# A change to a kernel

A Trainium2 kernel in raw Bass. Each change is traced through the code before it is run; then its result is given, and at the end why.

## The inputs

From the reference program:

~~~python
kernel_name = 'mk_xattn_seq_d4_seqx_r8_6295c4'
~~~

The reference program's inputs, by name, type and shape:

~~~text
x: float32 [4, 256, 512]
ctx_4096: float32 [4, 64, 512]
fside_BxSxS_0: float32 [4, 256, 256]
mask_BxS2_ik0: int32 [4, 64]
L0_xattn_lora_B: float32 [8, 512, 64]
L0_xattn_router_W: float32 [8, 512]
L0_xattn_router_b: float32 [8]
L1_xattn_Wq: float32 [512, 512]
L1_xattn_bq: float32 [512]
L1_xattn_Wk: float32 [512, 512]
L1_xattn_bk: float32 [512]
L1_xattn_Wv: float32 [512, 512]
L1_xattn_bv: float32 [512]
L1_xattn_Wo: float32 [512, 512]
L1_xattn_bo: float32 [512]
L1_xattn_ln_g: float32 [512]
L1_xattn_ln_b: float32 [512]
~~~

## The kernel

This version passes the check below. Parts that the changes do not touch are left out, as marked.

~~~python
from contextlib import ExitStack
import concourse.bass as bass
from concourse import mybir
ALU = mybir.AluOpType
ACT = mybir.ActivationFunctionType
F32 = mybir.dt.float32
F32R = mybir.dt.float32r
BF16 = mybir.dt.bfloat16
I32 = mybir.dt.int32
U32 = mybir.dt.uint32
AX_X = mybir.AxisListType.X
P = 128
B, S, H = 4, 256, 512
V = 64
NH, HD = 32, 16
NE, R = 8, 64
KC = H // P
ST = S // P
HC = P // HD
NBLK, LAYERS = 4, 2
UNITS = NBLK * LAYERS
TOPK = 8
SLOPE = 0.01
LORA_SCALE = 32.0 / R
QK_SCALE = HD ** -0.5
MASKED = -1e30
TAKEN = -2.0 ** 127
TAKEN_SCALE = -2.0 ** -119
TAKEN_BIAS = -255.0
NAN_LIMIT = 1e4
LN_EPS = 1e-5
PART = 2 * HD
STACKED = 3 * PART + 4
BANKS = 8
BANK = 512
WARM_UP = 5
POOL_LN = ()
LOADS = "xyz0 ctxT x0 loraB wk xyz1 x1 small wq wv wo"
PE_STEPS = """
mb0:0 dist0_0:7 dist0_1:5 lora0:6 dist0_2:2 dist0_3:4 router0:0 keys:6,7 lora1:2 mixed0:0,1 router1:2 values:4,5
mixed1:2,0 dist1_0:7 adjT0:4,5 ua0:3,6 ub0 uc0 dist1_1:4 dist1_2:5 ua1:1,2 qa0:7,3 qb0 dist1_3:6 ub1 sc0_0:4,5 qc0
uc1 sc0_1:0,1 lora2:6 adjT1:2,3 router2:0 dist2_0:1 sc0_2:4,5 sc0_3:6,7 qa1:3,2 dist2_1:7 qb1 dist2_2:4 shift0:5
dist2_3:1 lora3:6 mixed2:0,3 router3:5 sc1_0:6,7 qc1 ua2:0,4 w0_0:2,3 sc1_1:6,7 ub2 sc1_2:2,3 w0_1:6,7 uc2 w0_2:2,3
w0_3:6,7 at0_0:0,1,5 at0_1 at0_2 at0_3 sc1_3:6,7 qa2:3,2 qb2 shift1:0 mixed3:6,7 norm0:4,5 qc2 sc2_0:0,1 rows0:5,4
oa0 sc2_1:0,1 ob0 w1_0:2,3 oc0 sc2_2:6,7 w1_1:0,1 ua3:5,2 sc2_3:6,7 ub3 uc3 w1_2:6,7 shift2:5 at1_0:0,1,3 at1_1
w1_3:4,5 at1_2 at1_3 rows1:7,4 qa3:2,6 qb3 norm1:0,1 qc3 wa0_0:2,3,0 wb0_0 sc3_0:0,1 wc0_0 wd0_0 oa1 sc3_1:0,1
sc3_2:2,3 ob1 w2_0:0,1 oc1 w2_1:2,3 sc3_3:0,1 ga0_0:7,6 gb0_0 w2_2:2,3 at2_0:0,1,5 at2_1 gc0_0 gd0_0 w2_3:2,3
shift3:7 at2_2 at2_3 rows2:2,7 wa1_0:4,6,1 wb1_0 wc1_0 wd1_0 norm2:0,1 wa0_1:5,3,0 wb0_1 wc0_1 oa2 wd0_1 ob2 oc2
ga1_0:6,0 gb1_0 w3_0:4,5 gc1_0 gd1_0 w3_1:4,5 ga0_1:1,2 gb0_1 gc0_1 w3_2:6,7 at3_0:4,5,3 at3_1 dist3_0:0 w3_3:6,7
gd0_1 at3_2 at3_3 wa1_1:1,6,1 wb1_1 wc1_1 adjT2:4,5 dist3_1:7 wd1_1 wa0_2:3,2,0 wb0_2 wc0_2 norm3:0,1 wd0_2 ga1_1:7,6
gb1_1 gc1_1 gd1_1 ga0_2:2,0 gb0_2 gc0_2 gd0_2 wa2_0:6,1,1 wa1_2:7,3,0 wb1_2 wb2_0 wc1_2 wd1_2 wc2_0 rows3:0,2 oa3 ob3
oc3 ga1_2:6,7 gb1_2 gc1_2 gd1_2 wd2_0 wa0_3:0,4,0 wb0_3 wc0_3 wd0_3 ga2_0:7,5 gb2_0 gc2_0 gd2_0 dist3_2:2 dist3_3:3
wa1_3:6,1,1 wb1_3 wc1_3 ga0_3:5,4 wd1_3 gb0_3 gc0_3 gd0_3 adjT3:2,3 wa3_0:1,7,0 wb3_0 wc3_0 ga1_3:2,5 gb1_3 wd3_0
gc1_3 gd1_3 ga3_0:3,4 gb3_0 gc3_0 wa0_4:0,6,0 gd3_0 wb0_4 wc0_4 wd0_4 wa2_1:3,4,1 wb2_1 wc2_1 wd2_1 ga0_4:7,5 gb0_4
wa3_1:1,3,0 gc0_4 gd0_4 ga2_1:6,2 gb2_1 gc2_1 gd2_1 wb3_1 wc3_1 wd3_1 wa1_4:0,4,1 wb1_4 wc1_4 ga3_1:3,1 gb3_1 wd1_4
gc3_1 gd3_1 wa2_2:5,2,0 wb2_2 wc2_2 wd2_2 ga1_4:1,3 gb1_4 gc1_4 gd1_4 wa3_2:7,6,1 wb3_2 wc3_2 wd3_2 ga2_2:4,0 gb2_2
gc2_2 gd2_2 ga3_2:7,2 gb3_2 gc3_2 gd3_2 wa1_5:4,6,1 wb1_5 wc1_5 wd1_5 wa2_3:0,2,0 wb2_3 wc2_3 ga1_5:3,6 wd2_3 gb1_5
gc1_5 gd1_5 ga2_3:1,0 gb2_3 gc2_3 wa3_3:4,2,1 wb3_3 wc3_3 wd3_3 gd2_3 wa1_6:7,1,0 wb1_6 wc1_6 wd1_6 ga3_3:5,6 gb3_3
gc3_3 gd3_3 wa2_4:0,2,1 wb2_4 wc2_4 wd2_4 ga1_6:1,4 gb1_6 wa3_4:7,5,0 wb3_4 ga2_4:2,3 gc1_6 gd1_6 wc3_4 wd3_4 gb2_4
gc2_4 gd2_4 ga3_4:4,6 gb3_4 gc3_4 gd3_4 wa0_5:0,3,1 wb0_5 wc0_5 wd0_5 wa2_5:2,4,0 wb2_5 wc2_5 ga0_5:1,7 wd2_5 gb0_5
gc0_5 gd0_5 wa3_5:3,5,1 wb3_5 wc3_5 wd3_5 ga2_5:0,7 gb2_5 gc2_5 gd2_5 wa0_6:5,4,0 wb0_6 wc0_6 wd0_6 ga3_5:6,2 gb3_5
gc3_5 gd3_5 wa2_6:3,1,1 wb2_6 wc2_6 wd2_6 ga0_6:2,0 gb0_6 gc0_6 gd0_6 wa3_6:6,4,0 wb3_6 wc3_6 wd3_6 ga2_6:7,5 gb2_6
gc2_6 gd2_6 ga3_6:1,0 wa0_7:3,4,0 wb0_7 wc0_7 wd0_7 gb3_6 gc3_6 gd3_6 wa2_7:5,7,1 wb2_7 wc2_7 wd2_7 ga0_7:2,0 gb0_7
gc0_7 ga2_7:3,4 gb2_7 gc2_7 gd2_7 wa3_7:5,6,1 wb3_7 wc3_7 wd3_7 wa1_7:2,3,0 wb1_7 wc1_7 wd1_7 ga3_7:1,5 gb3_7 gd0_7
gc3_7 gd3_7 ga1_7:3,7 gb1_7 gc1_7 gd1_7
"""
ACT_STEPS = """
sq0 low0 rE0 lbh wqh low1 mh0_0 rE1 mh0_1 kh kb0 sq1 woh mh1_0 adjC0 xh0_0 mh1_1 xh0_1 sq2 qh0_0 xb0_0 qf0_0 qh0_1
xb0_1 qf0_1 xh1_0 low2 adjC1 xh1_1 rE2 kb1 qh1_0 sh0 qf1_0 xb1_1 low3 mh2_0 mh2_1 vb0 qh1_1 qf1_1 rE3 xb1_0 ex0_0
ex0_1 ex0_2 ex0_3 xh2_0 xh2_1 kb2 ac0_0 ac0_1 qh2_0 sh1 ah0_0 qh2_1 ah0_1 xb2_0 qf2_0 mh3_1 qf2_1 xb2_1 mh3_0 vb1
ex1_0 dev0 ex1_1 kb3 sh2 ex1_2 xh3_0 ex1_3 xh3_1 fh ph0_0 ac1_1 ac1_0 vb2 qf3_0 qh3_0 ph0_1 qf3_1 ah1_0 qh3_1 xb3_0
uh0_0 uh0_1 ah1_1 ex2_0 ex2_1 dev1 sq3 ex2_2 ph1_1 ex2_3 sh3 ph1_0 xb3_1 ph0_3 ph0_2 ac2_1 ac2_0 uh1_1 ah2_0 vb3
uh0_2 ah2_1 uh1_0 uh0_3 ex3_0 dev2 ex3_1 ex3_2 ph1_3 ph1_2 ph0_4 ex3_3 ac3_0 ac3_1 ph0_5 uh1_2 uh1_3 uh0_4 ph2_0
ah3_0 uh0_5 ph2_1 ah3_1 ph1_4 ph1_5 uh1_5 ph0_6 uh1_4 uh2_0 adjC2 ph0_7 uh2_1 dev3 ph1_7 uh0_7 ph1_6 uh0_6 uh1_7
ph3_0 uh1_6 ph3_1 adjC3 uh3_0 ph2_2 ph0_9 uh3_1 ph0_8 ph2_3 uh0_8 ph3_2 uh0_9 uh2_2 ph1_8 ph3_3 uh2_3 ph1_9 uh3_3
uh3_2 ph2_4 uh1_9 uh1_8 ph2_5 uh2_5 ph3_5 ph3_4 ph1_10 uh2_4 uh3_4 uh3_5 ph1_11 ph2_6 ph0_10 ph2_7 ph0_11 uh1_11
uh1_10 uh2_7 uh2_6 ph3_7 ph3_6 ph1_12 ph1_13 uh3_6 ph2_8 uh3_7 uh1_12 uh1_13 ph2_9 ph3_8 uh2_8 ph3_9 uh2_9 uh3_8
uh3_9 ph2_11 ph2_10 ph1_15 uh0_10 uh0_11 ph3_10 ph3_11 uh2_10 uh2_11 ph0_12 ph0_13 uh3_10 uh3_11 ph2_13 uh0_12 uh0_13
ph2_12 uh2_13 ph3_13 uh2_12 ph3_12 ph0_15 uh3_12 ph0_14 uh3_13 ph2_15 ph2_14 ph1_14 uh0_14 uh0_15 uh2_14 ph3_15
uh2_15 ph3_14 uh3_14 uh3_15 uh1_15 uh1_14
"""
DVE_STEPS = """
mr fa a_ready fm init near0_0 rA0 near0_1 near0_3 near0_2 rB0 rA1 mk ml0_0 rB1 kl vr ml0_1 near1_0 ml1_0 raw0_0
nan0_0 raw0_1 xl0_0 nan0_1 ml1_1 xl0_1 near1_1 near1_2 near1_3 raw1_0 mx0_0 nan1_0 raw1_1 mx0_1 xl1_0 nan1_1 rA2
mx0_3 xl1_1 mx0_2 near2_0 rB2 near2_1 sl0 near2_2 ml2_0 mx1_0 ml2_1 rA3 near2_3 rB3 mx1_1 raw2_0 mx1_2 nan2_0 raw2_1
nan2_1 xl2_0 xl2_1 mx1_3 rc0 sl1 dv0_0 dv0_1 al0_0 al0_1 mx2_0 ml3_1 mx2_1 ml3_0 st0_0 ce0_0 st0_1 mx2_2 ce0_1 ln0
mx2_3 raw3_0 nan3_0 sl2 raw3_1 nan3_1 xl3_0 lk0_0:0 xl3_1 rc1 fl lk0_1:2 dv1_1 dv1_0 al1_0 mx3_0 ul0_0 ul0_1 al1_1
mx3_1 mx3_2 st1_0 ce1_0 st1_1 mx3_3 ce1_1 ln1 lk1_1:1 lk1_0:0 pt0_0 lk0_2:3 pt0_1 lk0_3:2 sl3 rc2 dv2_0 dv2_1 al2_0
al2_1 ul1_0 ul0_2 ul1_1 st2_0 st2_1 ce2_0 pt1_0 ul0_3 lk1_2:1 ce2_1 ln2 pt0_2 pt1_1 lk1_3:0 lk0_4:2 pt0_3 lk0_5:3
# ... lines 90 to 102 left out
POOL_STEPS = """
# ... lines 104 to 109 left out
SP_STEPS = """
kst ld_xyz2 ks0 ld_x2 qsh0 qs0 ld_x3 sd0 qsh1 qs1 ks1 sd1 ld_fs qsh2 qs2 sd2 ks2 ld_xyz3 qsh3 sd3 ks3 qs3
"""
def steps_of(text):
    steps = []
    for word in text.split():
        name, _, where = word.partition(":")
        kind = name.rstrip("0123456789_")
        b, _, i = name[len(kind):].partition("_")
        steps.append((kind, int(b or 0), int(i or 0), tuple(int(k) for k in where.split(",") if k)))
    return steps
def xattn_graph_kernel(nc, xT, ctx, ctxT, mask, maskT, fsideT, lora_BT, router_WT, router_b,
                       WqT, bq_cols, WkT, bk_cols, WvT, bv, WoT, bo, ln_g, ln_b, out):
    pe_steps, act_steps, dve_steps, pool_steps, sp_steps = [
        steps_of(text) for text in (PE_STEPS, ACT_STEPS, DVE_STEPS, POOL_STEPS, SP_STEPS)]
    nth, steps_by_kind = {}, {}
    for steps in (pe_steps, act_steps, dve_steps, pool_steps, sp_steps):
        for kind, b, i, _ in steps:
            of_kind = steps_by_kind.setdefault(kind, [])
            nth[kind, b, i] = len(of_kind)
            of_kind.append((b, i))
    banks_of, p_buf, p_holder, u_buf, u_holder, read_before, holder = {}, {}, {}, {}, {}, {}, {}
    for kind, b, i, where in pe_steps:
        if kind == "wa":
            where, (u,) = where[:2], where[2:]
            u_buf[b, i], u_holder[b, i] = u, holder.get(("u", u))
            holder["u", u] = (b, i)
        if where:
            banks_of[kind, b, i] = where
            read_before[kind, b, i] = list(dict.fromkeys(holder[k] for k in where if k in holder))
        for part, k in enumerate(where):
            holder[k] = (kind, b, i, 0 if kind in ("keys", "values", "adjT", "sc", "w") else part)
    for kind, b, i, where in dve_steps:
        if kind == "lk":
# ... lines 144 to 146 left out
    with stack:
        def sb(name, shape, dt=F32, where=stack):
            return where.enter_context(nc.sbuf_tensor(name, shape, dt))
        def sem(name):
            return stack.enter_context(nc.semaphore(name))
        def under(*tensors):
            with ExitStack() as early:
                return [sb(name, shape, dt, early) for name, shape, dt in tensors]
        points = sb("points", [P, B, ST, H])
        adj = sb("adj", [P, B, KC, H], F32R)
        ident = sb("ident", [P, P])
        ident_h = sb("ident_h", [P, P], BF16)
# ... lines 159 to 203 left out
        half_col = sb("half_col", [P, 2])
        top8 = sb("top8", [P, KC, TOPK])
        bq_col = sb("bq_col", [P, KC])
        bk_col = sb("bk_col", [P, KC])
# ... lines 208 to 210 left out
        mask_col = sb("mask_col", [P, B])
        a_router = points[:, 3].rearrange("p t h -> p (t h)")[:, 0:KC * (R + NE)]\
            .rearrange("p (k n) -> p k n", k=KC)
        bv_all = points[:, 2, 0]
        xyz = [xyz_0[:], points[:, 1, 0], xyz_0[:], xyz_0[:]]
        xyz_n = [xyz_n0[:], points[:, 1, 1], xyz_n0[:], xyz_n0[:]]
        att_hi = adj[:, 2, 0:2].rearrange("p m (t s) -> p (m t) s", s=S)
        wo_hi = adj[:, 3]
        x_bo = [points[:, b].rearrange("p t h -> p (t h)").rearrange("p (c s) -> p c s", c=KC) for b in range(B)]
        front = ExitStack()
        def fb(name, shape, dt=F32):
            return sb(name, shape, dt, front)
        loraB_hi = fb("loraB_hi", [P, KC, H], F32R)
        loraB_raw, = under(("loraB_raw", [P, KC, H], F32))
# ... lines 225 to 248 left out
        for b in (0, 1):
            p_hi[b] = sb(f"p_hi{b}", [P, ST * H], F32R)
            p_lo[b] = sb(f"p_lo{b}", [P, ST * H], F32R)
        u_hi = sb("u_hi", [P, 2, KC, S], F32R)
        u_lo = sb("u_lo", [P, 2, KC, S], F32R)
        p_hi[2] = sb("p_hi2", [P, ST * H], F32R)
        p_lo[2] = sb("p_lo2", [P, ST * H], F32R)
        p_hi[3], p_lo[3] = p_hi3, p_lo3
        psum = [stack.enter_context(nc.psum_tensor(f"slot{k}", [P, 2 * BANK], F32)) for k in range(BANKS // 2)]
# ... lines 258 to 292 left out
        logits_ready = sem("logits_ready")
        mix_ready = sem("mix_ready")
        mixT_lo_ready = sem("mixT_lo_ready")
        raw_ready = sem("raw_ready")
        x1_ready = sem("x1_ready")
        x1_lo_ready = sem("x1_lo_ready")
        ctx_filled = sem("ctx_filled")
        k_lo_ready = sem("k_lo_ready")
        v_ready = sem("v_ready")
        near_ready = sem("near_ready")
        max_ready = sem("max_ready")
        shift_lo = sem("shift_lo")
        inv_ready = sem("inv_ready")
        att_ready = sem("att_ready")
        att_lo_ready = sem("att_lo_ready")
        var_ready = sem("var_ready")
        scale_ready = sem("scale_ready")
        centered = sem("centered")
        ln_dve = sem("ln_dve")
        fs_lo_ready = sem("fs_lo_ready")
        p_full_ready = sem("p_full_ready")
        u_lo_ready = sem("u_lo_ready")
        points_ready = sem("points_ready")
        sq_ready = sem("sq_ready")
        low_ready = sem("low_ready")
        lge_ready = sem("lge_ready")
        mixT_hi_ready = sem("mixT_hi_ready")
        x1_hi_ready = sem("x1_hi_ready")
        x_bo_ready = sem("x_bo_ready")
        q_ready = sem("q_ready")
        q_hi_ready = sem("q_hi_ready")
        k_hi_ready = sem("k_hi_ready")
        loraB_hi_ready = sem("loraB_hi_ready")
        wq_hi_ready = sem("wq_hi_ready")
        adj_copied = sem("adj_copied")
        shift_hi = sem("shift_hi")
        v_blk_ready = sem("v_blk_ready")
        prob_ready = sem("prob_ready")
        att_read = sem("att_read")
        att_hi_ready = sem("att_hi_ready")
        wo_hi_ready = sem("wo_hi_ready")
        dev_ready = sem("dev_ready")
        normed = sem("normed")
        fs_hi_ready = sem("fs_hi_ready")
        p_hi_ready = sem("p_hi_ready")
        u_hi_ready = sem("u_hi_ready")
        pool_step = sem("pool_step")
        idents = sem("idents")
        blk_consts = sem("blk_consts")
        k_stack_zero = sem("k_stack_zero")
        k_blk_zero = sem("k_blk_zero")
        rows_set = sem("rows_set")
        loraB_lo_ready = sem("loraB_lo_ready")
        wq_lo_ready = sem("wq_lo_ready")
        wo_lo_ready = sem("wo_lo_ready")
        k_blk_ready = sem("k_blk_ready")
        diag_ready = sem("diag_ready")
        half_ready = sem("half_ready")
        q_lo_ready = sem("q_lo_ready")
        adj_ready = sem("adj_ready")
        ln_pool = sem("ln_pool")
        p_lo_ready = sem("p_lo_ready")
        k_stored = sem("k_stored")
        k_stacked = sem("k_stacked")
        q_hi_stacked = sem("q_hi_stacked")
        q_lo_stacked = sem("q_lo_stacked")
        shift_stacked = sem("shift_stacked")
        stored = sem("stored")
        def after(eng, signal, kind, b=0, i=0, each=1):
            eng.wait_ge(signal, each * (nth[kind, b, i] + 1))
        def loaded(eng, name, count=1):
            eng.wait_ge(loads[name], 16 * count)
        def wait_ln(eng, b):
            if b in POOL_LN:
                after(eng, ln_pool, "pln", b)
            else:
                after(eng, ln_dve, "ln", b)
        def chain(eng, step):
            count = [0]
            def link(ins):
                count[0] += 1
                ins.then_inc(step, 1)
                eng.wait_ge(step, count[0])
            return link
        def flat(x, pattern="p c n -> p (c n)"):
            return x[:].rearrange(pattern)
        def half_of(x, i):
            return x[:, 2 * i:2 * i + 2].rearrange("p c n -> p (c n)")
        def unit(kind, n):
            return steps_by_kind[kind][n]
        def bank(kind, b, i=0, part=0):
            k = banks_of[kind, b, i][part]
            return psum[k // 2][:, (k % 2) * BANK:(k % 2 + 1) * BANK]
        def both_banks(kind, b, i=0):
            return psum[banks_of[kind, b, i][0] // 2]
        k_bounce = [nc.dram_tensor(f"k_{part}_bounce", (KC, P, B, V), F32, kind="Internal").ap()
                    for part in ("hi", "lo")]
        block = stack.enter_context(nc.Block())
        @block.sync
        def _(sp):
            def load(dst, src, name):
                sp.dma_start(dst, src).then_inc(loads[name], 16)
            def chunks(w):
                return w.rearrange("(c p) n -> p c n", p=P)
            def load_x(b):
                src = xT.rearrange("(c p) (b s) -> b p c s", p=P, b=B)[b]
                for c in range(0, KC, 2):
                    load(x_in[b % 2][:, c:c + 2], src[:, c:c + 2], f"x{b}_{c // 2}")
            def load_xyz(b):
                load(xyz[b][0:V, :], ctx[b], f"xyz{b}")
                load(xyz_n[b][0:V, :], ctx[b], f"xyz{b}")
            def load_first(name):
# ... lines 405 to 425 left out
                elif name == "small":
                    load(bk_col[:], bk_cols, "bk")
                    load(bq_col[:], bq_cols, "bq")
                    sp.dma_start(bo_col[:], bo.rearrange("(c p) -> p c", p=P), allow_slow_non_contiguous=True)\
                        .then_inc(loads["bo_col"], 16)
            for name in LOADS.split():
                load_first(name)
            def stack_queries(part, q, signal):
                for j in range(HC // 2):
                    sp.dma_start(q_stack[PART * part:PART * (part + 1), j::HC // 2, :].bitcast(F32),
                                 q[PART * j:PART * (j + 1)].bitcast(F32)).then_inc(signal, 16)
            for kind, b, i, _ in sp_steps:
                if kind == "ld_xyz":
                    after(sp, dist_done, "dist", 2 if b == 3 else 0, 3)
                    load_xyz(b)
                elif kind == "ld_x":
                    after(sp, x1_ready, "nan", b - 2, 0)
                    after(sp, x1_ready, "nan", b - 2, 1)
                    load_x(b)
                elif kind == "kst":
                    for n, (part, ready, count) in enumerate(((kT_hi, k_hi_ready, KC), (kT_lo, k_lo_ready, KC))):
                        sp.wait_ge(ready, count)
                        sp.dma_start(k_bounce[n].rearrange("c p b v -> p c (b v)"), part[:].bitcast(F32))\
                            .then_inc(k_stored, 16)
                elif kind == "ks":
                    if b == 0:
                        sp.wait_ge(k_stored, 32)
                        sp.wait_ge(k_stack_zero, 1)
                    else:
                        after(sp, weights_done, "w", b - 1, KC - 1)
                    for part, which in enumerate((0, 1, 0)):
                        for a in range(2):
                            row = PART * part + HD * a
                            src = k_bounce[which].rearrange("c (j a d) b v -> b a d (c j) v", a=2, d=HD)[b, a]
                            sp.dma_start(k_stack[row:row + HD, :, a, :].bitcast(F32), src).then_inc(k_stacked, 16)
                elif kind == "qsh":
                    after(sp, q_hi_ready, "qh", b, 0, each=2)
                    after(sp, q_hi_ready, "qh", b, 1, each=2)
                    if b >= 1:
                        after(sp, weights_done, "w", b - 1, KC - 1)
                    else:
                        sp.wait_ge(values_done, 1)
                        sp.wait_ge(keys_done, 1)
                    stack_queries(0, q_hi, q_hi_stacked)
                    stack_queries(1, q_hi, q_hi_stacked)
                elif kind == "qs":
                    after(sp, q_lo_ready, "ql", b, 0)
                    after(sp, q_lo_ready, "ql", b, 1)
                    stack_queries(2, q_lo, q_lo_stacked)
                elif kind == "sd":
                    after(sp, shift_hi, "sh", b)
                    after(sp, shift_lo, "sl", b)
                    if b >= 1:
                        after(sp, weights_done, "w", b - 1, KC - 1)
                    sp.dma_start(q_stack[3 * PART:STACKED].bitcast(F32), shiftT[:].bitcast(F32))\
                        .then_inc(shift_stacked, 16)
                elif kind == "ld_fs":
                    after(sp, update_done, "uc", B - 1)
                    load(fs_raw[:], fsideT.rearrange("k (c p) o -> p k c o", p=P), "fs")
            for b, i in steps_by_kind["pt"]:
                if i // 2 == UNITS - 1:
                    after(sp, points_ready, "pt", b, i)
                    sp.dma_start(out[b, P * (i % 2):P * (i % 2 + 1), :], points[:, b, i % 2]).then_inc(stored, 16)
            sp.wait_ge(stored, 2 * 16 * B)
        @block.tensor
        def _(pe):
            def mm(dst, lhsT, rhs, start, stop):
                return pe.matmul(dst, lhsT, rhs, start=start, stop=stop, skip_group_check=True)
            def split_products(ps, w_hi, w_lo, y_hi, y_lo, rows, cols):
                for c in cols:
                    for step, (w, y) in enumerate(((w_hi, y_hi), (w_lo, y_hi), (w_hi, y_lo))):
                        for k in rows:
                            last = mm(ps(c), w[:, k, c * P:(c + 1) * P], y[:, k, :], step == k == 0 and c % 2 == 0,
                                      step == 2 and k == KC - 1)
                return last
            def wait_read(kind, b, i, part):
                if kind == "lora":
                    after(pe, low_ready, "low", b)
                elif kind == "router":
                    after(pe, mix_ready, "rB", b, each=ST)
                elif kind == "mixed":
                    after(pe, mixT_lo_ready, "ml", b, part)
                elif kind == "ua":
                    after(pe, raw_ready, "raw", b, part)
                elif kind == "qa":
                    after(pe, q_ready, "qf", b, part, each=2)
                    after(pe, q_hi_ready, "qh", b, part, each=2)
                elif kind == "keys":
                    pe.wait_ge(k_lo_ready, KC)
# ... lines 515 to 528 left out
                elif kind == "at":
                    if part < 2:
                        after(pe, att_read, "ac", b, part)
                    else:
                        after(pe, inv_ready, "rc", b)
                elif kind == "norm":
                    after(pe, att_ready, "dv", b, part)
                elif kind == "rows":
                    if b in POOL_LN:
                        after(pe, normed, "nm", b, each=ST)
                    else:
                        after(pe, centered, "ce", b, part)
                elif kind == "wa":
                    after(pe, u_lo_ready, "ul", b, 2 * i + part)
                elif kind == "ga":
                    after(pe, points_ready, "pt", b, 2 * i + part)
            def cols_of(kind, b, i=0):
                return lambda c: bank(kind, b, i, c // 2)[:, (c % 2) * S:(c % 2 + 1) * S]
            pe.wait_ge(idents, 1)
            warm = psum[pe_steps[0][3][0] // 2]
            for n in range(WARM_UP):
                mm(warm[:, 0:P], ident[:], ident[:], True, True)
            for kind, b, i, _ in pe_steps:
                for held in read_before.get((kind, b, i), ()):
                    wait_read(*held)
                if kind == "lora":
# ... lines 555 to 558 left out
                    for k in range(KC):
                        if k % 2 == 0:
                            loaded(pe, f"x{b}_{k // 2}")
                        last = mm(ps[0:R + NE, 0:S], a_router[:, k, :], x_in[b % 2][:, k, :], k == 0, k == KC - 1)
                    last.then_inc(lora_done, 1)
                elif kind == "mb":
                    pe.wait_ge(ones_ready, 1)
                    pe.wait_ge(mask_row_ready, 1)
                    mm(bank("mb", b)[:, 0:B * V], ones_row[:], mask_row[:], True, True).then_inc(mask_spread, 1)
                elif kind == "keys":
                    ps = both_banks("keys", b)
                    loaded(pe, "wk")
                    pe.wait_ge(ctx_filled, 1)
                    for c in range(KC):
                        for k in range(KC):
                            last = mm(ps[:, c * B * V:(c + 1) * B * V], wk[:, k, c * P:(c + 1) * P], ctx_m[:, k, :],
                                      k == 0, k == KC - 1)
                    last.then_inc(keys_done, 1)
                elif kind == "values":
# ... lines 578 to 580 left out
                    for j in range(B // 2):
                        for k in range(KC):
                            last = mm(ps[:, j * H:(j + 1) * H], ctx_t[:, k, j * P:(j + 1) * P], wv[:, k, :],
                                      k == 0, k == KC - 1)
                    last.then_inc(values_done, 1)
# ... lines 586 to 592 left out
                elif kind == "dist":
                    loaded(pe, f"xyz{b}", 2)
                    after(pe, sq_ready, "sq", b)
                    pe.wait_ge(dve_consts, 2)
                    mm(bank("dist", b, i), xyz[b][:, i * P:(i + 1) * P], xyz_n[b], True, True).then_inc(dist_done, 1)
                elif kind == "adjT":
                    pe.wait_ge(idents, 2)
# ... lines 600 to 640 left out
                elif kind == "rows":
                    after(pe, x_bo_ready, "xb", b, 0, each=2)
                    after(pe, x_bo_ready, "xb", b, 1, each=2)
                    for t in range(ST):
                        for k in range(KC):
                            pe.matmul(bank("rows", b, 0, t)[:, k * P:(k + 1) * P], x_bo[b][:, k, t * P:(t + 1) * P],
                                      ident[:], start=k == 0, stop=False, is_transpose=True, skip_group_check=True)
                elif kind == "sc":
                    ps = both_banks("sc", b, i)
# ... lines 650 to 652 left out
                    for j in range(2):
                        c = 2 * (i % 2) + j
                        last = mm(ps[:, j * H:(j + 1) * H], q_hi[:, c, t * P:(t + 1) * P],
                                  k_blk_hi[:, c].rearrange("p h v -> p (h v)"), True, True)
                    last.then_inc(scores_done, 1)
# ... lines 658 to 664 left out
                elif kind == "w":
# ... lines 666 to 670 left out
                    for j in range(4):
                        pair = 4 * ((j + i) % KC) + j
                        last = mm(ps[:, j * S:(j + 1) * S],
                                  k_stack[0:STACKED, pair].rearrange("p h v -> p (h v)"), q_stack[0:STACKED, pair, :],
                                  True, True)
                    last.then_inc(weights_done, 1)
                elif kind == "at":
# ... lines 678 to 681 left out
                    for j in range(4):
                        c = (j + i) % KC
                        mm(ps[PART * j:PART * (j + 1), c * S:(c + 1) * S], v_blk[:, 4 * c + j, :],
                           probT[:, i % 2, j * S:(j + 1) * S], True, True)
                    for j in range(4):
                        c = (j + i) % KC
                        last = mm(sums[PART * c:PART * (c + 1), 0:S], sum_cols[:, j, :],
                                  probT[:, i % 2, j * S:(j + 1) * S], i == 0, i == KC - 1)
                    last.then_inc(attend_done, 1)
                elif kind == "norm":
# ... lines 692 to 694 left out
                    for c in (0, 2, 1, 3):
                        rows = slice(2 * PART * (c // 2), 2 * PART * (c // 2 + 1))
                        last = mm(ps[:, c * S:(c + 1) * S], row_of[rows, c % 2, :], inv_sums[rows, :], True, True)
                    last.then_inc(norm_done, 1)
                elif kind in ("oa", "ob", "oc"):
# ... lines 700 to 702 left out
                    for t in {"oa": (0, 1), "ob": (0,), "oc": (1,)}[kind]:
                        for k in (0, 1) if kind == "oa" else (2, 3):
                            for step, (aa, ww) in enumerate(((att_hi, wo_hi), (att_hi, wo_lo), (att_lo, wo_hi))):
                                last = mm(bank("rows", b, 0, t), aa[:, k, t * P:(t + 1) * P], ww[:, k, :],
                                          False, step == 2 and k == KC - 1)
                    if kind == "ob":
                        last.then_inc(half_output, 1)
                    elif kind == "oc":
                        last.then_inc(output_done, 1)
                elif kind == "wa":
                    after(pe, p_hi_ready, "ph", b, 2 * i)
                    pe.wait_ge(fs_lo_ready, 1)
                    cols = cols_of("wa", b, i)
                    for m in range(KC):
                        for ww in (fs_hi, fs_lo):
                            mm(cols(m), p_hi[b][:, m * P:(m + 1) * P], ww[:, i % NBLK, 0, :],
                               ww is fs_hi and m % 2 == 0, False)
                elif kind == "wb":
                    after(pe, p_lo_ready, "pl", b, 2 * i)
                    after(pe, p_hi_ready, "ph", b, 2 * i + 1)
                    cols = cols_of("wa", b, i)
                    for m in range(KC):
                        mm(cols(m), p_lo[b][:, m * P:(m + 1) * P], fs_hi[:, i % NBLK, 0, :], False, False)
                    for m in range(KC):
                        for ww in (fs_hi, fs_lo):
                            mm(cols(m), p_hi[b][:, H + m * P:H + (m + 1) * P], ww[:, i % NBLK, 1, :], False, False)
                elif kind in ("wc", "wd"):
                    after(pe, p_lo_ready, "pl", b, 2 * i + 1)
                    cols = cols_of("wa", b, i)
                    for m in (0, 1) if kind == "wc" else (2, 3):
                        last = mm(cols(m), p_lo[b][:, H + m * P:H + (m + 1) * P], fs_hi[:, i % NBLK, 1, :], False, True)
                    last.then_inc(wp_half if kind == "wc" else wp_done, 1)
                elif kind in ("ga", "gb"):
                    if kind == "ga":
                        after(pe, adj_ready, "diag", b)
                    after(pe, u_hi_ready, "uh", b, 2 * i + (kind == "gb"))
                    for o in range(ST):
                        for m in (0, 1) if kind == "ga" else (2, 3):
                            mm(bank("ga", b, i, o), u_hi[:, u_buf[b, i], m, o * P:(o + 1) * P], adj[:, b, m, :],
                               m == 0, False)
                elif kind in ("gc", "gd"):
                    o = 0 if kind == "gc" else 1
                    after(pe, u_lo_ready, "ul", b, 2 * i)
                    after(pe, u_lo_ready, "ul", b, 2 * i + 1)
                    for m in range(KC):
                        last = mm(bank("ga", b, i, o), u_lo[:, u_buf[b, i], m, o * P:(o + 1) * P],
                                  adj[:, b, m, :], False, m == KC - 1)
                    last.then_inc(spread_half if kind == "gc" else spread_done, 1)
        @block.scalar
        def _(act):
            act.dma_start(mask_row_i[:], mask.rearrange("b v -> (b v)").unsqueeze(0)).then_inc(loads["mask_all"], 16)
            act.dma_start(a_router[:, :, R:R + NE], router_WT.rearrange("(c p) n -> p c n", p=P))\
               .then_inc(loads["routerW"], 16)
            act.dma_start(rb_all[:], router_b.unsqueeze(0).broadcast_to([P, NE])).then_inc(loads["rb"], 16)
            for kind, b, i, _ in act_steps:
                if kind == "sq":
                    loaded(act, f"xyz{b}", 2)
                    act.activation(xyz_n[b][V:P, :], xyz_n[b][0:V, :], ACT.Square).then_inc(sq_ready, 1)
                elif kind == "lbh":
                    loaded(act, "loraB")
                    act.activation(flat(loraB_hi), flat(loraB_raw), ACT.Copy).then_inc(loraB_hi_ready, 1)
                elif kind == "wqh":
                    loaded(act, "wq")
                    act.activation(flat(wq_hi), flat(wq_raw), ACT.Copy).then_inc(wq_hi_ready, 1)
                elif kind == "kh":
                    loaded(act, "bk")
                    act.wait_ge(keys_done, 1)
                    ps = both_banks("keys", 0)
                    for c in range(KC):
# ... lines 772 to 781 left out
                elif kind == "adjC":
# ... lines 783 to 785 left out
                    act.wait_ge(dve_consts, 3)
                    act.activation(adj[:, b].rearrange("p m n -> p (m n)"),
                                   both_banks("adjT", b)[:].bitcast(BF16), ACT.Relu,
                                   bias=taken_bias[:], scale=TAKEN_SCALE).then_inc(adj_copied, 1)
# ... lines 790 to 839 left out
                elif kind == "kb":
# ... lines 841 to 846 left out
                    for j in range(KC):
                        rows = slice(PART * j, PART * (j + 1))
                        for a in range(2):
                            act.activation(k_blk_hi[rows, :, 2 * j + a, :],
# ... lines 851 to 953 left out
            def low_part(lo, full, hi, parts, ready):
                n = lo.shape[1] // parts
                for k in range(parts):
                    cut = slice(k * n, (k + 1) * n)
                    pool.tensor_tensor(lo[:, cut], full[:, cut], hi[:, cut].bitcast(F32), ALU.subtract)\
                        .then_inc(ready, 1)
# ... lines 960 to 1019 left out
        def _(dve):
# ... lines 1021 to 1025 left out
            for kind, b, i, _ in dve_steps:
# ... lines 1027 to 1084 left out
                elif kind in ("rA", "rB"):
# ... lines 1086 to 1093 left out
                    else:
# ... lines 1095 to 1097 left out
                        for t in range(ST):
                            dve.scalar_tensor_tensor(mix[:, t], tiles[:, t, 0:R].unsqueeze(1).broadcast_to([P, NE, R]),
                                                     inv[:, t:t + 1],
                                                     lge[:, t].unsqueeze(2).broadcast_to([P, NE, R]),
                                                     ALU.mult, ALU.mult).then_inc(mix_ready, 1)
                elif kind == "ml":
                    after(dve, mixT_hi_ready, "mh", b, i)
                    dve.tensor_tensor(half_of(mixT_lo, i), bank("mixed", b, 0, i), half_of(mixT_hi, i).bitcast(F32),
                                      ALU.subtract).then_inc(mixT_lo_ready, 1)
                elif kind == "raw":
                    raw = half_of(x_in[b % 2], i)
                    after(dve, update_done if i else update_half, "uc" if i else "ub", b)
                    dve.scalar_tensor_tensor(raw, bank("ua", b, 0, i), LORA_SCALE, raw, ALU.mult, ALU.add)\
                       .then_inc(raw_ready, 1)
                elif kind == "nan":
# ... lines 1113 to 1121 left out
                    link(dve.scalar_tensor_tensor(y, raw, 0.0, held, ALU.max, ALU.min))
                    link(dve.tensor_scalar(held.bitcast(U32), raw, 0.0, 0.0, ALU.mult, ALU.is_equal))
                    dve.copy_predicated(y, held.bitcast(U32), raw).then_inc(x1_ready, 1)
                elif kind == "xl":
# ... lines 1126 to 1141 left out
                elif kind == "rc":
# ... lines 1143 to 1147 left out
                    link(dve.tensor_copy(inv_hi[:], inv_full[:]))
                    dve.scalar_tensor_tensor(inv_sums[:], inv_hi[:].bitcast(F32), half_col[:, 1:2], inv_full[:], ALU.mult,
                                             ALU.subtract).then_inc(inv_ready, 1)
                elif kind == "dv":
                    after(dve, att_read, "ac", b, i)
                    after(dve, norm_done, "norm", b)
                    dve.tensor_tensor(half_of(attT, i), half_of(attT, i), both_banks("norm", b)[:, i * BANK:(i + 1) * BANK],
                                      ALU.mult).then_inc(att_ready, 1)
                elif kind == "al":
                    after(dve, att_hi_ready, "ah", b, i)
# ... lines 1158 to 1163 left out
                elif kind == "rd":
# ... lines 1165 to 1168 left out
                    dve.scalar_tensor_tensor(to_norm[:, b], mean_var[:, b, :, 0], -1.0, rstd[:, b],
                                             ALU.mult, ALU.mult).then_inc(scale_ready, 1)
                elif kind == "ce":
                    loaded(dve, "ln", 2)
                    after(dve, var_ready, "st", b, i)
                    dve.scalar_tensor_tensor(points[:, b, i], bank("rows", b, 0, i), mean_var[:, b, i, 0:1], g_all[:],
                                             ALU.subtract, ALU.mult).then_inc(centered, 1)
                elif kind == "ln":
                    after(dve, dev_ready, "dev", b)
# ... lines 1178 to 1180 left out
                    for t in range(ST):
                        last = dve.scalar_tensor_tensor(points[:, b, t], points[:, b, t], rstd[:, b, t:t + 1],
                                                        b_all[:], ALU.mult, ALU.add)
                    last.then_inc(ln_dve, 1)
                elif kind == "fl":
                    dve.wait_ge(fs_hi_ready, 1)
                    dve.tensor_tensor(fs_lo[:], fs_raw[:], fs_hi[:].bitcast(F32), ALU.subtract)\
                       .then_inc(fs_lo_ready, 1)
                elif kind == "lk":
                    if p_holder[b, i]:
                        after(dve, p_lo_ready, "pl", *p_holder[b, i])
                    else:
                        after(dve, x1_ready, "nan", B - 1, 0)
                        after(dve, x1_ready, "nan", B - 1, 1)
                    if i < 2:
                        wait_ln(dve, b)
                    else:
                        after(dve, points_ready, "pt", b, i - 2)
                    pts = points[:, b, i % 2]
                    dve.scalar_tensor_tensor(p_full[:, p_buf[b, i]], pts, SLOPE, pts, ALU.mult, ALU.max)\
                       .then_inc(p_full_ready, 1)
                elif kind == "ul":
                    u = u_buf[b, i // 2]
                    after(dve, u_hi_ready, "uh", b, i)
                    dve.tensor_tensor(half_of(u_lo[:, u], i % 2), bank("wa", b, i // 2, i % 2),
                                      half_of(u_hi[:, u], i % 2).bitcast(F32), ALU.subtract).then_inc(u_lo_ready, 1)
                elif kind == "pt":
                    pts = points[:, b, i % 2]
                    after(dve, spread_done if i % 2 else spread_half, "gd" if i % 2 else "gc", b, i // 2)
                    dve.scalar_tensor_tensor(pts, bank("ga", b, i // 2, i % 2), 1.0 / (TOPK + 1), pts,
                                             ALU.mult, ALU.add).then_inc(points_ready, 1)
def kernel(**inputs):
    import numpy as np
    import concourse.bacc as bacc
    from concourse.bass_utils import run_bass_kernel_spmd
    a = {k: np.asarray(v) for k, v in inputs.items()}
    ctx = a["ctx_4096"]
    arrays = {
        "xT": a["x"].reshape(B * S, H).T,
        "ctx": ctx,
        "ctxT": ctx.reshape(B * V, H).T,
        "mask": a["mask_BxS2_ik0"],
        "maskT": a["mask_BxS2_ik0"].T,
        "fsideT": a["fside_BxSxS_0"].transpose(0, 2, 1),
        "lora_BT": a["L0_xattn_lora_B"].transpose(0, 2, 1).reshape(NE * R, H),
        "router_WT": a["L0_xattn_router_W"].T,
        "router_b": a["L0_xattn_router_b"],
        "WqT": a["L1_xattn_Wq"].T, "bq": a["L1_xattn_bq"].reshape(KC, P).T,
        "WkT": a["L1_xattn_Wk"].T, "bk": a["L1_xattn_bk"].reshape(KC, P).T,
        "WvT": a["L1_xattn_Wv"].T, "bv": a["L1_xattn_bv"],
        "WoT": a["L1_xattn_Wo"].T, "bo": a["L1_xattn_bo"],
        "ln_g": a["L1_xattn_ln_g"], "ln_b": a["L1_xattn_ln_b"],
    }
    arrays = {k: np.ascontiguousarray(v) for k, v in arrays.items()}
    nc = bacc.Bacc("TRN2", target_bir_lowering=False, num_devices=1)
    args = [nc.dram_tensor(f"in_{k}", v.shape, mybir.dt.from_np(v.dtype), kind="ExternalInput").ap()
            for k, v in arrays.items()]
    out = nc.dram_tensor("out_points", (B, S, H), F32, kind="ExternalOutput").ap()
    xattn_graph_kernel(nc, *args, out)
    r = run_bass_kernel_spmd(nc, [{f"in_{k}": v for k, v in arrays.items()}], core_ids=[0])
    return r.results[0]["out_points"]
~~~

## The check

Each version is built for the chip and then run in the instruction-level simulator with its race detector on. The run must end, and the outputs must be finite and agree with the reference within bounds. A version can fail by a data race, a semaphore race, a deadlock, NaN or inf, wrong values, a read of memory that it has not written, or a refusal by the build. The simulator fills memory that was never written with NaN and refuses most reads of bytes that still belong to an earlier tile. The race detector takes semaphore waits and drains, with what follows from them, as order. Queue order serves between TensorE's matmuls and transposes, except in the row-tile case below; on another engine it does not order a compute instruction's write after an earlier compute instruction's read, whatever the distance. It also counts as data races, when nothing orders them, two engines on one PSUM bank and 32-partition quadrant, reads included; two matmuls from different row tiles of one tiling mode into one bank and quadrant; and two Pool instructions in which different Q7 cores both read or both write the same 16 partitions, the cores being counted from each operand's start partition. A wait on an engine's compute instruction covers its earlier compute instructions. Most reads of SBUF or PSUM bytes last written under another tensor's name are refused, padding included.

## Change 1, to the kernel above

~~~diff
--- before.py
+++ after.py
@@ -314,6 +314,8 @@
         u_lo_ready = sem("u_lo_ready")
         points_ready = sem("points_ready")
         sq_ready = sem("sq_ready")
+        tail_spread = sem("tail_spread")
+        tail_ready = sem("tail_ready")
         low_ready = sem("low_ready")
         lge_ready = sem("lge_ready")
         mixT_hi_ready = sem("mixT_hi_ready")
@@ -358,6 +360,8 @@
         q_lo_stacked = sem("q_lo_stacked")
         shift_stacked = sem("shift_stacked")
         stored = sem("stored")
+        tail = steps_by_kind["pt"][-1]
+        tail_cols = (slice(0, H // 2), slice(H // 2, H))
         def after(eng, signal, kind, b=0, i=0, each=1):
             eng.wait_ge(signal, each * (nth[kind, b, i] + 1))
         def loaded(eng, name, count=1):
@@ -483,10 +487,15 @@
                     after(sp, update_done, "uc", B - 1)
                     load(fs_raw[:], fsideT.rearrange("k (c p) o -> p k c o", p=P), "fs")
             for b, i in steps_by_kind["pt"]:
-                if i // 2 == UNITS - 1:
+                if (b, i) == tail:
+                    for part, cols in enumerate(tail_cols):
+                        sp.wait_ge(tail_ready, part + 1)
+                        sp.dma_start(out[b, P * (i % 2):P * (i % 2 + 1), cols], points[:, b, i % 2, cols])\
+                          .then_inc(stored, 16)
+                elif i // 2 == UNITS - 1:
                     after(sp, points_ready, "pt", b, i)
                     sp.dma_start(out[b, P * (i % 2):P * (i % 2 + 1), :], points[:, b, i % 2]).then_inc(stored, 16)
-            sp.wait_ge(stored, 2 * 16 * B)
+            sp.wait_ge(stored, 2 * 16 * B + 16)
         @block.tensor
         def _(pe):
             def mm(dst, lhsT, rhs, start, stop):
@@ -744,6 +753,13 @@
                     o = 0 if kind == "gc" else 1
                     after(pe, u_lo_ready, "ul", b, 2 * i)
                     after(pe, u_lo_ready, "ul", b, 2 * i + 1)
+                    if (b, 2 * i + o) == tail:
+                        for cols in tail_cols:
+                            for m in range(KC):
+                                last = mm(bank("ga", b, i, o)[:, cols], u_lo[:, u_buf[b, i], m, o * P:(o + 1) * P],
+                                          adj[:, b, m, cols], False, m == KC - 1)
+                            last.then_inc(tail_spread, 1)
+                        continue
                     for m in range(KC):
                         last = mm(bank("ga", b, i, o), u_lo[:, u_buf[b, i], m, o * P:(o + 1) * P],
                                   adj[:, b, m, :], False, m == KC - 1)
@@ -1206,6 +1222,13 @@
                                       half_of(u_hi[:, u], i % 2).bitcast(F32), ALU.subtract).then_inc(u_lo_ready, 1)
                 elif kind == "pt":
                     pts = points[:, b, i % 2]
+                    if (b, i) == tail:
+                        for part, cols in enumerate(tail_cols):
+                            dve.wait_ge(tail_spread, part + 1)
+                            dve.scalar_tensor_tensor(pts[:, cols], bank("ga", b, i // 2, i % 2)[:, cols],
+                                                     1.0 / (TOPK + 1), pts[:, cols], ALU.mult, ALU.add)\
+                               .then_inc(tail_ready, 1)
+                        continue
                     after(dve, spread_done if i % 2 else spread_half, "gd" if i % 2 else "gc", b, i // 2)
                     dve.scalar_tensor_tensor(pts, bank("ga", b, i // 2, i % 2), 1.0 / (TOPK + 1), pts,
                                              ALU.mult, ALU.add).then_inc(points_ready, 1)
~~~

### Trace

1. The diff, hunk by hunk.
   - Two semaphores, `tail_spread` and `tail_ready`, are created.
   - `tail` is the last `pt` entry of the DVE list, and `tail_cols` is (0:256, 256:512).
   - SP: the store of the tail tile becomes two stores of [128, 256], each after `tail_ready`. The final wait rises from 128 to 144.
   - PE: the `gc`/`gd` step that feeds the tail runs its `u_lo` products in two column halves of one bank. Each half increments `tail_spread`, and `continue` skips the `spread_half`/`spread_done` increment.
   - DVE: the tail `pt` becomes two half-width `scalar_tensor_tensor` instructions. Each waits on `tail_spread` and increments `tail_ready` in place of `points_ready`.

2. Which step is the tail? Lines 90 to 102 of `DVE_STEPS` are left out, so the last `pt` is not printed. The PE list ends `ga1_7:3,7 gb1_7 gc1_7 gd1_7`, and the ACT list ends `uh1_15 uh1_14`. The natural tail is `pt1_15`: b=1, i=15, so i // 2 = 7 and o = 1, which means `gd1_7` in part 1, bank 7. `bank` gives `psum[3][:, 512:1024]` for it. The steps below use this reading and note where another tail would matter.

3. Does dropping an increment leave a waiter short? The original tail waits for `after(dve, spread_done, "gd", 1, 7)`. `gd1_7` is the last of 32 `gd` words, so that wait was for 32. The increments dropped are number 32 of `spread_done` and the tail's increment of `points_ready`.
   - On `spread_done`, waits for the other 31 `gd` steps need at most 31, and all 31 of those increments are still made.
   - On `points_ready`, `nth` of the tail is the highest `pt` index, so only the tail itself would need 64. `lk` waits on `i - 2` with i at most 15, so it never names `pt1_15`.
   - `wait_read` for `ga` names a `pt` only for banks reused later, and no PE step follows `gd1_7`.
   - Were the tail fed by a step that is not the last of its kind, the counts would fall short. With `gd1_7` they do not.

4. SP counts. Originally there are 2 tiles × 4 batches = 8 stores, so 8 × 16 = 128 = `2 * 16 * B`. Now there are 7 whole stores and 2 halves: 9 × 16 = 144 = `2 * 16 * B + 16`. The only wait on `stored` is for the full total, so no intermediate value is used. The tail is last in `steps_by_kind["pt"]`, so the branch is reached last; `tail_ready` goes 1, then 2, from one in-order engine. The half stores read columns 0:256, then 256:512, of `points[:, 1, 1]`, each after the DVE write it needs. The count agrees.

5. Operands of the new PE instructions. The moving operand `adj[:, b, m, cols]` is F32R with 256 unit-step columns. The stationary operand `u_lo[:, u_buf[1, 7], m, 128:256]` is unchanged. The output is 256 fp32 within one 2 KiB bank. `start` is False, so no bits of the bank are cleared. The earlier `ga`/`gb` products wrote all 512 columns (m = 0 with `start`), so the bits are set and both halves accumulate. For each half m runs 0, 1, 2, 3, so the same four terms reach each column. The arithmetic is the same.

6. Trips of the PE loop, and what DVE can do between them.
   - Before the first trip: PE waits for `ul1_14` and `ul1_15`; `ga`/`gb` are earlier on the same queue.
   - First trip: cols 0:256, four matmuls into bank 7 columns 0:256. The fourth carries `last.then_inc(tail_spread, 1)`, making the value 1.
   - Second trip: cols 256:512, four matmuls into bank 7 columns 256:512. The fourth makes it 2.

   On DVE, part 0 runs `dve.wait_ge(tail_spread, 0 + 1)`. It is met by the first trip's increment. DVE then reads `bank("ga", 1, 7, 1)[:, 0:256]`, which is bank 7, partitions 0 to 127.

7. Question: can that read be live while PE writes the same bank? PE goes straight from the first trip to the second with no wait between them. The only waits in the step are the two `u_lo_ready` waits before both trips. Nothing tells PE that DVE has read, since `tail_ready` is awaited only by SP. On the DVE side, value 1 covers the first trip's matmuls and the earlier ones, but not the second trip's four. So DVE's read of columns 0:256 and the four writes to columns 256:512 have no order between them in either direction.

8. Do the disjoint columns save it? The Trainium skill's PSUM page says two engines collide on a bank and 32-partition quadrant whatever columns they touch, and that disjoint columns of one bank were measured to raise the error. The matmuls write 128 output partitions, since the stationary operand has 128 columns, and DVE reads all 128, so all four quadrants are shared. The check likewise counts two engines on one bank and quadrant as a data race, reads included. Columns do not separate the two.

9. Does a similar split in the unchanged code show otherwise? `wc` and `wd` split by m in (0, 1) and (2, 3), and `cols_of` maps c // 2 to the part, so each half has its own bank. `gc` and `gd` also write separate banks, o = 0 and o = 1. Those early releases hand over a bank that PE has finished with. The new release hands over a bank that PE is about to write four more times, so it differs in the point that matters.

10. Does the finding depend on the unseen tail? If the tail were `pt1_14`, the branch would run in `gc1_7` on bank 3 with the same two trips and the same wait of 1. Any other `pt` gives the same pattern on its own bank. A tail whose feeder is not last of its kind would add a short count, but the unordered pair would still be there.

11. Remaining DVE and SP places. The two DVE halves read and write `pts[:, cols]` in place on disjoint columns, so they need no order between them. The earlier writer of that tile is `pt1_13`, long before: `lk1_15` waits for it on the same engine, and the chain through `u_lo` lies between. DVE part 1 waits for 2, after all PE writes, and is ordered. SP's first half store reads columns 0:256 while DVE writes 256:512, which are disjoint SBUF bytes.

12. Weighing. Counts, operands and SBUF order close. One fault remains: after `dve.wait_ge(tail_spread, 1)`, DVE reads bank 7 while PE's second trip writes bank 7 in the same quadrants, unordered by any semaphore. It rests on the missing order rather than on a rare schedule, and with PE's next matmuls issued back to back an actual overlap is likely too. No build refusal or deadlock is seen ahead of it. The forecast is a data race, as a PSUM bank conflict between TensorE and VectorE.

Verdict before the run: it fails with a data race (chance of passing: 4 in 100).

### Result

The version failed with a data race.

~~~text
PsumBankConflict: PSUM bank conflict (core 0): DVE READ(slot3) and the earlier PE WRITE(slot3) both use PSUM bank 7, partitions 0-31, and nothing orders them: the earlier instruction is PE instruction #2210 and engine DVE is only synchronized with PE instructions through #2206.
Prior Instruction I-3421 :  PE Matmult out=[dt.float32@slot3_set+768:[[1024, 128], [1, 256]]] in=[dt.float32r@adj_set+3840:[[8192, 128], [1, 256]], dt.float32r@u_lo_set+896:[[2048, 128], [1, 128]]] start_tensor_calc=False stop_tensor_calc=True tile_size=(128, 128) tile_position=(0, 0)  update:S[tail_spread]++1
Current Instruction I-5411 : DVE TensorScalarPtr wait:S[tail_spread]>=1 out=[dt.float32@points_set+1536:[[4096, 128], [1, 256]]] in=[dt.float32@slot3_set+512:[[1024, 128], [1, 256]], 0.1111111111111111, dt.float32@points_set+1536:[[4096, 128], [1, 256]]] op0=AluOpType.mult reverse0=False op1=AluOpType.add reverse1=False apply_transpose=False is_tensor_scalar_addr=False is_scalar_tensor_tensor=True is_tensor_tensor_scan=False negate_second_output=False  update:S[tail_ready]++1
~~~

## Trying a fix

Step 7 found it: `slot3_set+768`, written by PE #2210, is the second trip's half of bank 7; wait 1 covers only #2206 while DVE reads `slot3_set+512`. Both halves were already accumulated there, so here DVE is made to await both trips; moving one half would reroute its earlier products too.

~~~diff
--- before.py
+++ after.py
@@ -1225,5 +1225,5 @@
                     if (b, i) == tail:
                         for part, cols in enumerate(tail_cols):
-                            dve.wait_ge(tail_spread, part + 1)
+                            dve.wait_ge(tail_spread, len(tail_cols))
                             dve.scalar_tensor_tensor(pts[:, cols], bank("ga", b, i // 2, i % 2)[:, cols],
                                                      1.0 / (TOPK + 1), pts[:, cols], ALU.mult, ALU.add)\
~~~

Both DVE halves now wait for 2, the increment on PE's last matmul, so no bank 7 write remains unordered. PE never waits on `tail_ready`, hence no cycle. The half-width DVE results and stores stay separate, with `tail_ready` at 1 then 2 and `stored` at 144. The overlap of PE with DVE is given up. The remaining risk is a fault in the final stores that the first message hid; their columns are disjoint, so it is small. Chance of passing: 96 in 100.

The patched version passed the check.

The run confirms that a wait for both increments of `tail_spread` orders the DVE reads of the bank, and that the counts of `tail_ready` and `stored` close; the patched version was not run on a chip. The patch cures the fault. It gives up the overlap of PE's second trip with the first DVE half, so the PE split and its first increment now release nothing early. The first store may still overlap the second DVE half.

## Why change 1 failed

The deciding rule is in the check and on the Trainium skill's PSUM page: accesses of two engines to one bank and 32-partition quadrant must be ordered, disjoint columns notwithstanding. The passing kernel was protected by one wait on `spread_done`, met only after all of `gd1_7`'s matmuls.

A chip is exposed too: the page measured `PSUM_COLLISION`, status 1004, and wrong read data for such pairs. That these two overlap in time is likely, not run.

The trace in hindsight. The forecast was right. Steps 6 to 8 decided it, and they hold. Recounted: 32 `gd` steps, 64 `pt` steps (16 for each of four batches, since the list itself is partly left out), 7 × 16 + 2 × 16 = 144, bank 7 at `psum[3][:, 512:1024]`. Step 2 rested on the left-out lines of `DVE_STEPS`; the message settles it, since `points_set+1536` is b=1, second row tile, and `u_lo_set+896` is buffer 0, m=3, columns from 128, as `wa1_7:2,3,0` and `gd1_7` give. Step 10 stated that the finding did not hang on that guess. The trace named no second fault, and the patched version showed none.

To carry over. When a consumer on another engine is released after part of a PSUM bank is finished, check whether the producer still writes that bank and quadrant afterwards; a release by columns needs a separate bank for each part, or else an order: the consumer waits for the producer's last write to the bank and quadrant, or the producer waits for the consumer's read before it writes there again.
